# A change to a kernel

A Trainium2 kernel in Tile. Each change is traced through the code before it is run; then its result is given, and at the end why.

## The inputs

From the reference program:

~~~python
kernel_name = 'mk_gps_d2_gnn_r8_40cd40'
~~~

The reference program's inputs, by name, type and shape:

~~~text
x: float32 [1250, 512]
src: int32 [40000]
dst: int32 [40000]
edge_attr_8: float32 [40000, 8]
L0_gnn_Wq: float32 [512, 512]
L0_gnn_bq: float32 [512]
L0_gnn_Wk: float32 [512, 512]
L0_gnn_bk: float32 [512]
L0_gnn_Wv: float32 [512, 512]
L0_gnn_bv: float32 [512]
L0_gnn_Wo: float32 [512, 512]
L0_gnn_bo: float32 [512]
L0_gnn_ln_att_g: float32 [512]
L0_gnn_ln_att_b: float32 [512]
L0_gnn_ln_ff_g: float32 [512]
L0_gnn_ln_ff_b: float32 [512]
L0_gnn_W1: float32 [1024, 512]
L0_gnn_b1: float32 [1024]
L0_gnn_W2: float32 [512, 1024]
L0_gnn_b2: float32 [512]
L0_mix_Wq: float32 [512, 8, 64]
L0_mix_bq: float32 [8, 64]
L0_mix_Wk: float32 [512, 8, 64]
L0_mix_bk: float32 [8, 64]
L0_mix_Wv: float32 [512, 8, 64]
L0_mix_bv: float32 [8, 64]
L0_mix_Wo: float32 [8, 64, 512]
L0_mix_bo: float32 [512]
L0_mix_ln1_scale: float32 [512]
L0_mix_ln1_bias: float32 [512]
L0_mix_W1: float32 [512, 256]
L0_mix_b1: float32 [256]
L0_mix_W2: float32 [256, 512]
L0_mix_b2: float32 [512]
L0_mix_ln2_scale: float32 [512]
L0_mix_ln2_bias: float32 [512]
L0_ffn_ln_g: float32 [512]
L0_ffn_ln_b: float32 [512]
L0_ffn_Wq: float32 [512, 512]
L0_ffn_Wk: float32 [512, 512]
L0_ffn_Wv: float32 [512, 512]
L0_ffn_Wo: float32 [512, 512]
L0_ffn_qn_g: float32 [64]
L0_ffn_kn_g: float32 [64]
L0_ffn_gate_W: float32 [512, 8]
L0_ffn_gate_b: float32 [8]
L0_ffn_W1: float32 [8, 512, 256]
L0_ffn_b1: float32 [8, 256]
L0_ffn_W2: float32 [8, 256, 512]
L0_ffn_b2: float32 [8, 512]
L1_gnn_W_gcn: float32 [512, 512]
L1_gnn_b_gcn: float32 [512]
L1_gnn_W_dense: float32 [512, 512]
L1_gnn_b_dense: float32 [512]
L1_mix_w_qkv: float32 [1536, 512]
L1_mix_w_proj: float32 [512, 512]
L1_mix_b_proj: float32 [512]
L1_mix_w_q: float32 [8, 64]
L1_mix_w_k: float32 [8, 64]
L1_ffn_w_q: float32 [512, 512]
L1_ffn_keys: float32 [8, 256, 2, 32]
L1_ffn_weight_down_embed: float32 [8192, 512]
L1_ffn_weight_up_embed: float32 [8192, 512]
~~~

## The kernel

This version passes the check below. Parts that the changes do not touch are left out, as marked.

~~~python
import math
from contextlib import ExitStack
import numpy as np
import concourse.bass as bass
import concourse.tile as tile
from concourse import mybir
from concourse.masks import make_identity
from concourse._compat import with_exitstack
F32 = mybir.dt.float32
BF16 = mybir.dt.bfloat16
I32 = mybir.dt.int32
U32 = mybir.dt.uint32
AF = mybir.ActivationFunctionType
OP = mybir.AluOpType
AX = mybir.AxisListType
PSUM = bass.MemoryType.PSUM
DRAM = bass.MemoryType.DRAM
SYNC = mybir.DependencyInfo(mybir.DependencyClass.Sync, mybir.DependencyReason.DATA)
P = 128
N = 1250
NP = 1280
NT = NP // P
TAIL = N - (NT - 1) * P
C = 512
KC = C // P
H = 8
D = C // H
E = 40000
EF = E // P
EC = EF + 1
EREM = E - EF * P
G = 8
CH = H + 1
NKEY = NP * NP
NG = -(-EC // G)
NROW = NKEY + (G + 1) * P
BIG = 1.0e30
LOWEST = -3.0e38
WSHIFT = 40.0
CHUNKS = ((0, 512), (512, 512), (1024, 256))
GROUPS = ((0, 4), (4, 4), (8, 2))
NEXP = 8
TOPK = 16
NKEYS = 256
COLS = {}
# ... lines 46 to 51 left out
NCOL = sum(n for _, n in COLS.values())
MIX_ROWS = ("mix_bk", "mix_bv", "mix_bo", "ln1_s", "ln1_b", "mix_b2", "ln2_s", "ln2_b")
GNN_ROWS = ("gnn_bv", "gnn_bo", "gnn_b2")
L1_ROWS = ("dense_b", "proj_b")
@with_exitstack
def tile_gps_layers(ctx: ExitStack, tc: tile.TileContext, a, out):
    nc = tc.nc
    const = ctx.enter_context(tc.tile_pool(name="const", bufs=1))
    s_psum = ctx.enter_context(ExitStack())
    psum = s_psum.enter_context(tc.tile_pool(name="psum", bufs=1, space=PSUM))
    dram = ctx.enter_context(tc.tile_pool(name="dram", bufs=1, space=DRAM))
    def ps_mm(shape=(P, 512), name="mm"):
        return psum.tile(list(shape), F32, tag="mm", bufs=4, name=name)
    def ps_acc(shape=(P, 512), name="acc"):
        return psum.tile(list(shape), F32, tag="acc", bufs=2, name=name)
    def ps_tr(shape=(P, 512), name="tr"):
        return psum.tile(list(shape), F32, tag="tr", bufs=2, name=name)
    ident = const.tile([P, P], F32, name="ident")
    make_identity(nc, ident)
    ones = const.tile([P, P], F32, name="ones")
    nc.vector.memset(ones, 1.0)
    diff = const.tile([P, P], F32, name="diff")
    nc.gpsimd.iota(diff, pattern=[[1, P]], base=0, channel_multiplier=-1,
                   allow_small_or_imprecise_dtypes=True)
    tri_t = const.tile([P, P], F32, name="tri_t")
    nc.vector.tensor_scalar(tri_t, diff, 0.0, None, op0=OP.is_ge)
    identb = const.tile([P, P], BF16, name="identb")
    nc.vector.tensor_copy(identb, ident)
    onesb = const.tile([P, P], BF16, name="onesb")
    nc.vector.memset(onesb, 1.0)
    cspread = const.tile([P, 2, P], F32, name="cspread")
# ... lines 83 to 87 left out
    cmask = const.tile([P, P], F32, name="cmask")
    nc.vector.tensor_scalar(cmask, diff, 0.0, -BIG, op0=OP.is_gt, op1=OP.mult)
    cols = const.tile([P, NCOL], F32, name="cols")
    nc.scalar.dma_start(cols, a["cols"])
    def col(name, j=0, n=1, p0=0, p1=P):
        c0 = COLS[name][0] + j
        return cols[p0:p1, c0:c0 + n]
    def rows_bc(pool, src, n, width=C, name="rows", eng=nc.sync):
        t = pool.tile([P, n, width], F32, name=name)
        eng.dma_start(t.rearrange("p r c -> p (r c)"),
                          bass.AP(tensor=src.tensor, offset=src.offset, ap=[[0, P], [1, n * width]]))
        return t
    def load_w(pool, name, kc, n, tag="w", bufs=None, eng=nc.sync):
        t = pool.tile([P, kc, n], F32, tag=tag, name=name, bufs=bufs)
        eng.dma_start(t, a[name].rearrange("(c p) o -> p c o", p=P))
        return t
    def rsqrt(pool, v, shape, eps, name, tag="rs"):
        w = pool.tile(shape, F32, tag=tag + "w", name=name + "w")
        nc.vector.tensor_scalar_add(w, v, eps)
        s = pool.tile(shape, F32, tag=tag + "s", name=name + "s")
        nc.scalar.activation(s, w, AF.Sqrt)
        r = pool.tile(shape, F32, tag=tag + "r", name=name + "r")
        nc.vector.reciprocal(r, s)
        nc.vector.tensor_mul(s, r, r)
        nc.vector.tensor_mul(s, s, w)
        nc.vector.tensor_scalar(s, s, -0.5, 1.5, op0=OP.mult, op1=OP.add)
        nc.vector.tensor_mul(r, r, s)
        return r
    def norm_stats(pool, x_t, eps, name):
        st = pool.tile([P, 6], F32, tag="ln_st", name=name + "st")
        nc.vector.bn_stats(st, x_t)
        mv = pool.tile([P, 2], F32, tag="ln_mv", name=name + "mv")
        nc.vector.bn_aggr(mv, st)
        return mv[:, 0:1], rsqrt(pool, mv[:, 1:2], [P, 1], eps, name)
    def norm(pool, dst, x_t, eps, name):
        m, r = norm_stats(pool, x_t, eps, name)
        nc.vector.tensor_scalar(dst, x_t, m, r, op0=OP.subtract, op1=OP.mult)
    def norm_affine(pool, dst, x_t, eps, g, b, name):
        m, r = norm_stats(pool, x_t, eps, name)
        nc.vector.scalar_tensor_tensor(dst, x_t, m, g, op0=OP.subtract, op1=OP.mult)
        nc.vector.scalar_tensor_tensor(dst, dst, r, b, op0=OP.mult, op1=OP.add)
    def transposed(dst, tiles, t, gain=None, shift=None):
        ps = ps_tr((P, KC, P))
        for c in range(KC):
            nc.tensor.transpose(ps[:, c, :], tiles[:, c * P:(c + 1) * P], ident)
        to = dst[:, :, t * P:(t + 1) * P]
        if gain is None:
            nc.any.tensor_copy(to, ps)
        else:
            for c in range(KC):
                nc.vector.tensor_scalar(to[:, c, :], ps[:, c, :], col(gain, c), col(shift, c),
                                        op0=OP.mult, op1=OP.add)
    def mm(ps, pairs):
        for i, (l, r) in enumerate(pairs):
            nc.tensor.matmul(ps, lhsT=l, rhs=r, start=i == 0, stop=i == len(pairs) - 1)
    def node_mm(ps, xT, t, w, n0=0, n1=C):
        mm(ps, [(xT[:, c, t * P:(t + 1) * P], w[:, c, n0:n1]) for c in range(xT.shape[1])])
    def chan_mm(ps, w, m, xT, c0, cn):
        mm(ps, [(w[:, c, m * P:(m + 1) * P], xT[:, c, c0:c0 + cn]) for c in range(xT.shape[1])])
    adj = dram.tile([NROW, CH], F32, name="adj")
    key_d = dram.tile([EC, P], F32, name="key_d")
    cnt_d = dram.tile([NP, NP], F32, name="cnt_d")
    q_d = dram.tile([P, KC, NP], F32, name="q_d")
    xm_d = dram.tile([NP, C], F32, name="xm_d")
    xb_d = dram.tile([NP, C], F32, name="xb_d")
    x1_d = dram.tile([NP, C], F32, name="x1_d")
    s_xn = ctx.enter_context(ExitStack())
    pxn = s_xn.enter_context(tc.tile_pool(name="xn", bufs=1, side="right"))
    xn = pxn.tile([P, NT, C], F32, tag="xn", name="xn")
    s_edge = ctx.enter_context(ExitStack())
    pe = s_edge.enter_context(tc.tile_pool(name="edge", bufs=1, side="right"))
    s_tmp = ctx.enter_context(ExitStack())
    ptmp = s_tmp.enter_context(tc.tile_pool(name="edgetmp", bufs=1, side="right"))
    zrow = ptmp.tile([P, 1800], F32, name="zrow")
# ... lines 162 to 168 left out
    def edge_column(name, src, width, dt, fill):
        t = ptmp.tile([P, EC, width] if width > 1 else [P, EC], dt, name=name)
        nc.vector.memset(t[:, EF], fill) if width > 1 else nc.vector.memset(t[:, EF:EC], fill)
        nc.scalar.dma_start(t[:, :EF], src[0:EF * P].rearrange(
            "(p j) k -> p j k" if width > 1 else "(p j) -> p j", j=EF))
        tail = src[EF * P:E]
        nc.scalar.dma_start(t[:EREM, EF] if width > 1 else t[:EREM, EF:EC],
                          tail if width > 1 else tail[:, None])
        return t
# ... lines 178 to 180 left out
    spare_i = pe.tile([P, G + 1], I32, name="spare_i")
    nc.gpsimd.iota(spare_i, pattern=[[P, G + 1]], base=NKEY, channel_multiplier=1)
    spare = pe.tile([P, G + 1], F32, name="spare")
    nc.vector.tensor_copy(spare, spare_i)
    key = pe.tile([P, EC], F32, name="key")
    srcf = pe.tile([P, EC], F32, name="srcf")
    nc.vector.tensor_copy(srcf, src_i)
    nc.vector.tensor_copy(key, dst_i)
    nc.vector.scalar_tensor_tensor(key, key, float(NP), srcf, op0=OP.mult, op1=OP.add)
# ... lines 190 to 195 left out
    for c0 in range(0, EC, P):
        cn = min(P, EC - c0)
        ps = ps_tr((P, P))
        nc.tensor.transpose(ps[:cn, :], key[:, c0:c0 + cn], ident)
        kt = ptmp.tile([P, P], F32, tag="kt", name="kt", bufs=2)
        nc.vector.tensor_copy(kt[:cn], ps[:cn, :])
        nc.scalar.dma_start(key_d[c0:c0 + cn, :], kt[:cn])
    mx = pe.tile([P, H], F32, name="mx")
    nc.vector.tensor_reduce(mx, wgt.rearrange("p j h -> p h j"), axis=AX.X, op=OP.max)
    ps = ps_tr((P, P))
    nc.tensor.transpose(ps[:H, :], mx, ident)
    mxt = pe.tile([H, 1], F32, name="mxt")
    nc.vector.tensor_reduce(mxt, ps[:H, :], axis=AX.X, op=OP.max)
    ps = ps_tr((P, P))
# ... lines 210 to 215 left out
    w3 = pe.tile([P, EC, W3], BF16, name="w3")
# ... lines 217 to 223 left out
    upto = pe.tile([P, G, P], BF16, name="upto")
# ... lines 225 to 227 left out
    pew = s_edge.enter_context(tc.tile_pool(name="edgew", bufs=2, side="right"))
    scattered = []
    def scatter_edges():
        for c0 in range(0, EC, G):
            g = min(G, EC - c0)
            kr = pew.tile([P, G * P], F32, name="kr")
# ... lines 234 to 236 left out
            cnt = pew.tile([P, G], F32, name="before")
            acc = ps_acc((P, G, W3), name="pairs")
            for c in range(g):
                n = (c + 1) * P
                eq = pew.tile([P, G * P], BF16, name="eq", bufs=3)
# ... lines 242 to 248 left out
            tot = pew.tile([P, G, CH], F32, name="tot", bufs=NG)
            nc.vector.tensor_reduce(tot[:, :g], acc[:, :g].rearrange("p c (t n) -> p c n t", t=3),
                                    axis=AX.X, op=OP.add)
            row = pew.tile([P, G], F32, name="row")
            nc.vector.scalar_tensor_tensor(row[:, :g], cnt[:, :g], 1.0, keyrel[:, c0:c0 + g],
                                           op0=OP.is_equal, op1=OP.mult)
            idx = pew.tile([P, G], I32, name="idx", bufs=NG)
            nc.vector.tensor_tensor(idx[:, :g], row[:, :g], spare[:, :g], op=OP.add)
            prev, cur = (scattered[-1] if scattered else []), []
            for c in range(g):
# ... lines 259 to 263 left out
                for x in prev:
                    tc.add_manual_dep(st.ins, x.ins.name, SYNC, reason="rows of groups may agree")
# ... lines 266 to 269 left out
    def pump(n):
        for _ in range(n):
            next(edges, None)
    with tc.tile_pool(name="mix", bufs=1) as pm, tc.tile_pool(name="mixw", bufs=2) as pw:
# ... lines 274 to 280 left out
        def row(name):
            return rows[:, MIX_ROWS.index(name), :]
        xnT = pm.tile([P, KC, NP], F32, tag="a", name="xnT")
        def load_x(t):
            x_t = pw.tile([P, C], F32, tag="x_t", name="x_t")
            if t == NT - 1:
                nc.vector.memset(x_t, 0.0)
                nc.sync.dma_start(x_t[:TAIL], a["x"][t * P:N, :])
            else:
                nc.sync.dma_start(x_t, a["x"][t * P:(t + 1) * P, :])
            return x_t
# ... lines 292 to 296 left out
        bqe = pm.tile([P, KC], F32, name="bqe")
# ... lines 298 to 300 left out
        kp = pm.tile([P, NT, C], F32, tag="b", name="kp")
        va = pm.tile([P, NT, H, D + 1], F32, tag="c", name="va")
# ... lines 303 to 314 left out
        qpT = pm.tile([P, KC, NP], F32, tag="d", name="qpT")
        for c0, cn in CHUNKS:
# ... lines 317 to 322 left out
        kv = pm.tile([P, KC, 2, D + 1], F32, name="kv")
# ... lines 324 to 337 left out
        h = pm.tile([P, NT, C], F32, tag="b", name="h")
        hT = pm.tile([P, KC, NP], F32, tag="a", name="hT")
        for t in range(NT):
            tc0 = slice(t * P, (t + 1) * P)
            at = pw.tile([P, H, D], F32, tag="at", name="at")
            rden = pw.tile([P, H], F32, tag="rden", name="rden")
# ... lines 344 to 351 left out
            aT = pw.tile([P, KC, P], F32, tag="aT", name="aT")
# ... lines 353 to 361 left out
        hid = pm.tile([P, 2, NP], F32, tag="c", name="hid")
        for c0, cn in CHUNKS:
# ... lines 364 to 368 left out
        for t in range(NT):
# ... lines 370 to 372 left out
            f = pw.tile([P, C], F32, tag="f", name="f")
# ... lines 374 to 379 left out
    def shift_row(pool, qt, mx):
        for i in range(2):
            ps = ps_tr((P, 4, P), name="shift")
            for j in range(4):
                nc.tensor.matmul(ps[D:D + 1, j, :], lhsT=mx[:, 4 * i + j:4 * i + j + 1], rhs=ident,
                                 start=True, stop=True)
            nc.scalar.activation(qt[D:D + 1, 4 * i:4 * i + 4, :], ps[D:D + 1], AF.Copy, scale=-1.0)
    def weighted_values(pool, qt, kT, va, groups, weigh, name):
        att = pool.tile([P, H, D], F32, tag="att", name=name)
        n_tiles = sum(n for _, n in groups)
        for i in range(2):
            acc = ps_acc((P, 4, D + 1), name="av")
            for j in range(4):
                hd = 4 * i + j
                done = 0
                for gi, (d0, dn) in enumerate(groups):
                    ps = ps_mm((P, 4, P), name="st")
                    for k in range(dn):
                        nc.tensor.matmul(ps[:, k, :], lhsT=kT[:, hd, (d0 + k) * P:(d0 + k + 1) * P],
                                         rhs=qt[:, hd, :], start=True, stop=True)
                    e = pool.tile([P, 4, P], F32, tag="e", name="e", bufs=3)
# ... lines 401 to 406 left out
            den = pool.tile([P, 4], F32, tag="den", name="den")
            nc.vector.tensor_copy(den, acc[:, :, D])
            nc.vector.scalar_tensor_tensor(den, den, 0.0, den, op0=OP.is_equal, op1=OP.add)
            rden = pool.tile([P, 4], F32, tag="rden", name="rden")
            nc.vector.reciprocal(rden, den)
            nc.vector.tensor_tensor(att[:, 4 * i:4 * i + 4, :], acc[:, :, :D],
                                    rden[:, :, None].to_broadcast([P, 4, D]), op=OP.mult)
        return att.rearrange("p h d -> p (h d)")
    def half(e):
        return slice(e * D, (e + 1) * D)
    s_gkv = ctx.enter_context(ExitStack())
    pg = s_gkv.enter_context(tc.tile_pool(name="gkv", bufs=1))
    kT = pg.tile([P, KC, NP], F32, name="kT")
    va = pg.tile([P, NT, C], F32, name="gva")
    with tc.tile_pool(name="gqkv", bufs=2) as pq:
# ... lines 422 to 425 left out
        zT = pq.tile([P, KC, NP], F32, name="zT", bufs=1)
        for t in range(NT):
            z = pq.tile([P, C], F32, tag="z", name="z")
            norm(pq, z, xn[:, t, :], 1e-5, "lnz")
            transposed(zT, z, t, "att_g", "att_b")
            xb = pq.tile([P, C], F32, tag="xb", name="xb")
            nc.vector.tensor_tensor(xb, xn[:, t, :], gbv[:, 1, :], op=OP.add)
            nc.scalar.dma_start(xb_d[t * P:(t + 1) * P, :], xb)
        for c0, cn in CHUNKS:
            for m in range(KC):
                ps = ps_mm()
                chan_mm(ps[:, :cn], wk, m, zT, c0, cn)
                nc.vector.tensor_scalar(kT[:, m, c0:c0 + cn], ps[:, :cn], col("gnn_bk", m), None, op0=OP.add)
                ps = ps_mm()
                chan_mm(ps[:, :cn], wq, m, zT, c0, cn)
                qs = pq.tile([P, 512], F32, tag="qs", name="qs", bufs=3)
                nc.scalar.activation(qs[:, :cn], ps[:, :cn], AF.Identity, bias=col("gnn_bq", m))
                nc.sync.dma_start(q_d[:, m, c0:c0 + cn], qs[:, :cn])
                pump(1)
        for t in range(NT):
            ps = ps_mm()
            node_mm(ps, zT, t, wv)
            nc.vector.tensor_tensor(va[:, t, :], ps, gbv[:, 0, :], op=OP.add)
# ... lines 449 to 453 left out
    SW = 256
    adj_v = adj[0:NKEY, :].rearrange("(d s) c -> d (s c)", s=NP)
    with (tc.tile_pool(name="gatt", bufs=1) as pa, tc.tile_pool(name="gattw", bufs=2) as pw,
          tc.tile_pool(name="gpsum", bufs=1, space=PSUM) as psum):
        def ps_pair(name):
            return psum.tile([P, 2, 512], F32, tag="pair", bufs=2, name=name)
        def ps_one(shape=(P, 512), dt=F32, name="one"):
            return psum.tile(list(shape), dt, tag="one", bufs=1, name=name)
        wo = load_w(pa, "gnn_WoT", KC, C)
        svs = [pa.tile([P, KC, 2, D], BF16, name=f"gsv{i}") for i in range(2)]
        for sv in svs:
            nc.gpsimd.memset(sv, 0.0)
        pick = pa.tile([P, 2, 32], F32, name="pick")
# ... lines 467 to 469 left out
        pid = pa.tile([P, 1], F32, name="pid")
        nc.gpsimd.iota(pid, pattern=[[0, 1]], base=0, channel_multiplier=1,
                       allow_small_or_imprecise_dtypes=True)
        spread = pa.tile([P, KC, P], F32, name="gspread")
        for m in range(KC):
            for e in range(2):
                hd = 2 * m + e
                nc.vector.tensor_scalar(spread[:, m, half(e)], pid.to_broadcast([P, D]),
                                        float(32 * (hd % 4) + hd // 4), None, op0=OP.is_equal)
        def load_slabs(s0):
            slabs = []
            for d in range(NT):
                sl = pw.tile([P, SW, CH], F32, tag="slab", name="slab", bufs=11)
                ld = nc.sync.dma_start(sl.rearrange("p s c -> p (s c)"),
                                       adj_v[d * P:(d + 1) * P, s0 * CH:(s0 + SW) * CH])
                for x in scattered[-1]:
                    tc.add_manual_dep(ld.ins, x.ins.name, SYNC, reason="all edges are in")
                slabs.append(sl)
            return slabs
        def find_max(s0, slabs):
            q = pw.tile([P, KC, SW], F32, tag="q", name="q")
            nc.scalar.dma_start(q, q_d[:, :, s0:s0 + SW])
            sh = pw.tile([P, KC, SW], BF16, tag="sh", name="sh")
            for i in range(SW // P):
                t = s0 // P + i
                mine = slice(i * P, (i + 1) * P)
                cnt = pa.tile([P, NP], F32, name="cnt")
                none = pw.tile([P, NP], BF16, tag="none", name="none")
                mxc = pw.tile([P, H, len(CHUNKS)], F32, tag="mxc", name="mxc")
                for g, (d0, dn) in enumerate(GROUPS):
                    ps = ps_one((P, 4, P), name="cntps")
                    for k in range(dn):
                        nc.tensor.transpose(ps[:, k, :], slabs[d0 + k][:, mine, H], ident)
                    to = slice(d0 * P, (d0 + dn) * P)
                    nc.scalar.copy(cnt[:, to], ps.rearrange("p d x -> p (d x)")[:, :dn * P])
                    nc.vector.tensor_scalar(none[:, to], cnt[:, to], 0.0, -BIG, op0=OP.is_equal, op1=OP.mult)
                    for m in range(KC):
                        st = ps_pair("sc")
# ... lines 508 to 510 left out
                        for e in range(2):
                            junk = pw.tile([P, 512], BF16, tag="junk", name="junk")
# ... lines 513 to 517 left out
                mx = pw.tile([P, H], F32, tag="mx", name="mx")
                nc.vector.tensor_reduce(mx, mxc, axis=AX.X, op=OP.max)
                nc.vector.scalar_tensor_tensor(mx, mx, -0.1 * BIG, mx, op0=OP.is_gt, op1=OP.mult)
                sv = svs[i]
                hi = sv[:, :, :, 0]
                mv = mx.rearrange("p (m e) -> p m e", m=KC)
                nc.vector.tensor_scalar_mul(hi, mv, -1.0)
                nc.vector.scalar_tensor_tensor(sv[:, :, :, 1], mv, -1.0, hi, op0=OP.mult, op1=OP.subtract)
                pt = ps_one((P, KC, P), BF16, "shT")
                for m in range(KC):
                    nc.tensor.transpose(pt[:, m, :], sv[:, m].rearrange("p e d -> p (e d)"), identb)
                nc.scalar.copy(sh[:, :, mine], pt)
            return q, sh
        def attend(s0, slabs, q, sh):
            avs = [psum.tile([P, 2, SW], F32, tag="av", bufs=2, name="av") for _ in range(2)]
            dn = psum.tile([P, SW], F32, tag="dn", bufs=1, name="dn")
            for d in range(0, NT, 2):
                for g in range(2):
                    exs = []
                    for i in range(2):
                        m = 2 * g + i
                        st = ps_pair("st")
                        for e in range(2):
                            nc.tensor.matmul(st[:, e, :], lhsT=onesb[half(e), :],
                                             rhs=sh[half(e), m, None, :].to_broadcast([D, 2, SW]),
                                             start=True, stop=False, skip_group_check=True)
                        for k in range(2):
# ... lines 545 to 549 left out
                        ex = pw.tile([P, 2, SW, 2], F32, tag="ex", name="ex", bufs=3)
                        nc.scalar.activation(ex.rearrange("p k s e -> p e (k s)"), st, AF.Exp, scale=0.125)
                        for k in range(2):
                            nc.vector.scalar_tensor_tensor(ex[:, k], ex[:, k], 2.0,
                                                           slabs[d + k][:, :, 2 * m:2 * m + 2],
                                                           op0=OP.min, op1=OP.mult)
                        exs.append(ex)
                    for i in range(2):
# ... lines 558 to 571 left out
            rd = pw.tile([P, SW], F32, tag="rd", name="rd")
            nc.scalar.copy(rd, dn)
            nc.vector.scalar_tensor_tensor(rd, rd, 0.0, rd, op0=OP.is_equal, op1=OP.add)
            nc.vector.reciprocal(rd, rd)
            attT = pa.tile([P, KC, SW], F32, name="attT")
            for m in range(KC):
                bc = ps_one(name="bc")
                nc.tensor.matmul(bc[:, :SW], lhsT=spread[:, m, :], rhs=rd, start=True, stop=True)
                bs = pw.tile([P, SW], F32, tag="bs", name="bs")
                nc.scalar.copy(bs, bc[:, :SW])
                nc.vector.tensor_tensor(attT[:, m, :], avs[m // 2][:, m % 2, :], bs, op=OP.mult)
            for i in range(SW // P):
                t = s0 // P + i
                x1 = pw.tile([P, C], F32, tag="x1", name="x1")
# ... lines 586 to 601 left out
    psum = s_psum.enter_context(tc.tile_pool(name="psum2", bufs=1, space=PSUM))
    pxn = ctx.enter_context(tc.tile_pool(name="xn2", bufs=1))
    X = ctx.enter_context(tc.tile_pool(name="X", bufs=1)).tile([P, NT, C], F32, name="X")
    with tc.tile_pool(name="gff", bufs=1) as pf, tc.tile_pool(name="gffw", bufs=2) as pw:
        w1 = load_w(pf, "gnn_W1T", KC, 1024, tag="w1")
        w2 = load_w(pf, "gnn_W2T", 8, C, tag="w2")
        zT = pf.tile([P, KC, NP], F32, name="zT2")
        for t in range(NT):
            nc.sync.dma_start(X[:, t, :], x1_d[t * P:(t + 1) * P, :])
            z = pw.tile([P, C], F32, tag="z", name="z")
            norm(pw, z, X[:, t, :], 1e-5, "lnf")
            transposed(zT, z, t, "ff_g", "ff_b")
        for c0, cn in CHUNKS:
            hT = pw.tile([P, 8, 512], F32, tag="hT", name="hT")
            for m in range(8):
                ps = ps_mm()
                chan_mm(ps[:, :cn], w1, m, zT, c0, cn)
                nc.scalar.activation(hT[:, m, :cn], ps[:, :cn], AF.Silu, bias=col("gnn_b1", m))
            for t in range(c0 // P, (c0 + cn) // P):
                xm = pw.tile([P, C], F32, tag="xm", name="xm", bufs=3)
                nc.scalar.dma_start(xm, xm_d[t * P:(t + 1) * P, :])
                ps = ps_mm()
                node_mm(ps, hT, t - c0 // P, w2)
                nc.vector.tensor_tensor(X[:, t, :], ps, X[:, t, :], op=OP.add)
                nc.vector.tensor_tensor(X[:, t, :], X[:, t, :], xm, op=OP.add)
    with tc.tile_pool(name="fy", bufs=1) as py:
        yT = py.tile([P, KC, NP], F32, name="yT")
        s_psum.close()
        with (tc.tile_pool(name="fatt", bufs=1) as pf, tc.tile_pool(name="fattw", bufs=2) as pw,
              tc.tile_pool(name="fpsum", bufs=1, space=PSUM) as psum):
            def ps_pair(name):
                return psum.tile([P, 2, 512], F32, tag="pair", bufs=2, name=name)
# ... lines 634 to 636 left out
            gains = pf.tile([P, 2], F32, name="gains")
# ... lines 638 to 641 left out
            hxT = pxn.tile([P, KC, NP], F32, tag="xn", name="hxT")
            qT = pf.tile([P, KC, NP], F32, name="fqT")
            kT = pf.tile([P, KC, NP], F32, name="fkT")
            va = pf.tile([P, NT, C], F32, name="fva")
            sh = pf.tile([P, KC, NP], BF16, name="fsh")
            svs = [pf.tile([P, KC, 2, D], BF16, name=f"fsv{i}") for i in range(2)]
            for sv in svs:
                nc.gpsimd.memset(sv, 0.0)
            def unit_heads(dst, t, w, gain, name):
                ps = psum.tile([P, C], F32, tag="mm", bufs=1, name="mm")
                node_mm(ps, hxT, t, w)
                sq = pw.tile([P, C], F32, tag="sq", name="sq")
                nc.scalar.activation(sq, ps, AF.Square)
                ss = pw.tile([P, H], F32, tag="ss", name="ss")
                nc.vector.tensor_reduce(ss, sq.rearrange("p (h d) -> p h d", h=H), axis=AX.X, op=OP.add)
                r = rsqrt(pw, ss, [P, H], 1e-12, name, tag="l2")
                u = pw.tile([P, H, D], F32, tag="u", name="u")
                nc.vector.tensor_tensor(u, ps.rearrange("p (h d) -> p h d", h=H),
                                        r[:, :, None].to_broadcast([P, H, D]), op=OP.mult)
                pt = ps_pair("ut")
                for m in range(KC):
                    nc.tensor.transpose(pt[:, 0, m * P:(m + 1) * P],
                                        u[:, 2 * m:2 * m + 2, :].rearrange("p h d -> p (h d)"), ident)
                nc.scalar.activation(dst[:, :, t * P:(t + 1) * P],
                                     pt[:, 0, :].rearrange("p (m n) -> p m n", m=KC), AF.Copy, scale=gain)
            for t in range(NT):
                z = pw.tile([P, C], F32, tag="z", name="z")
# ... lines 669 to 671 left out
                for c in range(KC):
                    nc.tensor.transpose(pt[:, 0, c * P:(c + 1) * P], z[:, c * P:(c + 1) * P], ident)
                for c in range(KC):
                    nc.vector.tensor_scalar(hxT[:, c, t * P:(t + 1) * P], pt[:, 0, c * P:(c + 1) * P],
                                            col("hx_g", c), col("hx_b", c), op0=OP.mult, op1=OP.add)
                ps = ps_pair("v")
                node_mm(ps[:, 0, :], hxT, t, wv)
                nc.scalar.copy(va[:, t, :], ps[:, 0, :])
                unit_heads(kT, t, wk, gains[:, 1:2], "kn")
                unit_heads(qT, t, wq, gains[:, 0:1], "qn")
            wo = load_w(pf, "L0_ffn_Wo", KC, C, bufs=3)
            def half(e):
                return slice(e * D, (e + 1) * D)
            def find_max(t):
                groups = [(k0, min(512, (t + 1) * P - k0)) for k0 in range(0, (t + 1) * P, 512)]
                ng = len(groups) + 1
                mxc = pw.tile([P, H, ng], F32, tag=f"mxc{ng}", name="mxc")
                for m in range(KC):
                    for i, (k0, kn) in enumerate(groups):
# ... lines 691 to 694 left out
                        last = i == len(groups) - 1
                        n = kn - P if last else kn
                        if n:
                            nc.vector.tensor_reduce(mxc[:, 2 * m:2 * m + 2, i], st[:, :, :n],
                                                    axis=AX.X, op=OP.max)
                        if last:
                            for e in range(2):
                                junk = pw.tile([P, P], BF16, tag="junk", name="junk")
                                for x in ([ng - 1] if n else [i, ng - 1]):
                                    nc.vector.tensor_tensor_reduce(
                                        out=junk, in0=st[:, e, n:kn], in1=cmask, scale=1.0, scalar=LOWEST,
                                        op0=OP.add, op1=OP.max, accum_out=mxc[:, 2 * m + e, x:x + 1])
                mx = pw.tile([P, H], F32, tag="mx", name="mx")
# ... lines 708 to 711 left out
                nc.vector.tensor_scalar_mul(hi, mv, -1.0)
                nc.vector.scalar_tensor_tensor(sv[:, :, :, 1], mv, -1.0, hi, op0=OP.mult, op1=OP.subtract)
                pt = psum.tile([P, KC, P], BF16, tag="mm", bufs=1, name="shT")
                for m in range(KC):
                    nc.tensor.transpose(pt[:, m, :], sv[:, m].rearrange("p e d -> p (e d)"), identb)
                nc.scalar.copy(sh[:, :, t * P:(t + 1) * P], pt)
            def attend(c0, cn):
                attT = pw.tile([P, KC, 512], F32, tag="attT", name="attT", bufs=1)
                jn = (c0 + cn) // P
                for g in range(2):
                    av = [psum.tile([P, 512], F32, tag="av", bufs=2, name="av") for _ in range(2)]
                    dn = psum.tile([P, 512], F32, tag="dn", bufs=1, name="dn")
                    for j in range(jn):
# ... lines 725 to 727 left out
                        for i in range(2):
# ... lines 729 to 736 left out
                            ex = pw.tile([P, 2, 512], F32, tag="ex", name="ex", bufs=4)
                            nc.scalar.activation(ex[:, :, :n], st[:, :, :n], AF.Exp, scale=0.125)
                            if s0 == j * P:
                                nc.vector.scalar_tensor_tensor(
                                    ex[:, :, :P], ex[:, :, :P], 2.0,
                                    tri_t[:, None, :].to_broadcast([P, 2, P]), op0=OP.min, op1=OP.mult)
                            es.append(ex)
                        to = slice(s0 - c0, cn)
                        for i in range(2):
                            for e in range(2):
# ... lines 747 to 749 left out
                        for i in range(2):
                            for e in range(2):
                                r = 64 * i + 32 * e
                                nc.tensor.matmul(dn[r:r + 32, to], lhsT=ones[:, :32], rhs=es[i][:, e, :n],
                                                 start=j == 0, stop=j == jn - 1)
                    rd = pw.tile([P, 512], F32, tag="rd", name="rd")
                    nc.vector.reciprocal(rd[:, :cn], dn[:, :cn])
                    for i in range(2):
                        bc = psum.tile([P, 512], F32, tag="mm", bufs=1, name="bc")
                        nc.tensor.matmul(bc[:, :cn], lhsT=cspread[:, i, :], rhs=rd[:, :cn],
                                         start=True, stop=True)
                        bs = pw.tile([P, 512], F32, tag="bs", name="bs")
                        nc.scalar.copy(bs[:, :cn], bc[:, :cn])
                        nc.vector.tensor_tensor(attT[:, 2 * g + i, :cn], av[i][:, :cn], bs[:, :cn], op=OP.mult)
                for m in range(KC):
                    ps = ps_pair("y")
# ... lines 766 to 771 left out
        psum = s_psum.enter_context(tc.tile_pool(name="psum2", bufs=1, space=PSUM))
        with tc.tile_pool(name="moe", bufs=1) as pf, tc.tile_pool(name="moew", bufs=2) as pw:
            gw = load_w(pf, "L0_ffn_gate_W", KC, NEXP, tag="gw")
            gb = rows_bc(pf, a["L0_ffn_gate_b"], 1, NEXP, name="gb")
            eb2 = pf.tile([NEXP, C], F32, name="eb2")
            nc.sync.dma_start(eb2, a["L0_ffn_b2"])
            gate = pf.tile([P, NT, NEXP], F32, name="gate")
            for t in range(NT):
                ps = ps_tr((P, NEXP))
                node_mm(ps, yT, t, gw, 0, NEXP)
                nc.vector.tensor_tensor(gate[:, t, :], ps, gb[:, 0, :], op=OP.add)
            gr = pf.tile([P, NT], F32, name="gr")
            nc.vector.tensor_reduce(gr, gate, axis=AX.X, op=OP.max)
            nc.vector.tensor_tensor(gate, gate, gr[:, :, None].to_broadcast([P, NT, NEXP]), op=OP.subtract)
            nc.scalar.activation(gate, gate, AF.Exp)
            nc.vector.tensor_reduce(gr, gate, axis=AX.X, op=OP.add)
            nc.vector.reciprocal(gr, gr)
            nc.vector.tensor_tensor(gate, gate, gr[:, :, None].to_broadcast([P, NT, NEXP]), op=OP.mult)
            for t in range(NT):
                ps = ps_tr((P, P))
                nc.tensor.transpose(ps[:NEXP, :], gate[:, t, :], ident)
                gT = pw.tile([NEXP, P], F32, tag="gT", name="gT")
                nc.any.tensor_copy(gT, ps[:NEXP, :])
                ps = ps_mm()
                nc.tensor.matmul(ps, lhsT=gT, rhs=eb2, start=True, stop=True)
                nc.vector.tensor_tensor(X[:, t, :], X[:, t, :], ps, op=OP.add)
            for e in range(NEXP):
                w1 = pw.tile([P, KC, 256], F32, tag="w1", name="w1", bufs=3)
                nc.sync.dma_start(w1, a["L0_ffn_W1"][e].rearrange("(c p) o -> p c o", p=P))
                w2 = pw.tile([P, 2, C], F32, tag="w2", name="w2", bufs=3)
                nc.sync.dma_start(w2, a["L0_ffn_W2"][e].rearrange("(c p) o -> p c o", p=P))
                for c0, cn in CHUNKS:
                    hT = pw.tile([P, 2, 512], F32, tag="hT", name="hT", bufs=3)
                    for m in range(2):
                        ps = ps_mm()
                        chan_mm(ps[:, :cn], w1, m, yT, c0, cn)
                        nc.scalar.activation(hT[:, m, :cn], ps[:, :cn], AF.Gelu_apprx_tanh,
                                             bias=col("moe_b1", 2 * e + m))
                    for t in range(c0 // P, (c0 + cn) // P):
                        ps = ps_mm()
                        node_mm(ps, hT, t - c0 // P, w2)
                        nc.vector.scalar_tensor_tensor(X[:, t, :], ps, gate[:, t, e:e + 1], X[:, t, :],
                                                       op0=OP.mult, op1=OP.add)
    with tc.tile_pool(name="l1", bufs=1) as pl, tc.tile_pool(name="l1w", bufs=2) as pw:
        brow = rows_bc(pl, a["l1_rows"], len(L1_ROWS), name="l1rows")
        adjT = pl.tile([P, NT, NP], F32, name="adjT")
        for t in range(NT):
            nc.scalar.dma_start(adjT[:, t, :], cnt_d[t * P:(t + 1) * P, :])
        wg = load_w(pl, "gcn_WgT", KC, C, bufs=3)
        wd = load_w(pl, "L1_gnn_W_dense", KC, C, bufs=3)
        xs = pxn.tile([P, NT, C], F32, tag="xn", name="xs")
        xT = pl.tile([P, KC, NP], F32, name="l1xT")
        for t in range(NT):
            norm(pw, xs[:, t, :], X[:, t, :], 1e-5, "ln1")
            transposed(xT, xs[:, t, :], t)
        wgd = pl.tile([P, KC, C], F32, name="wgd")
        for m in range(KC):
            ps = ps_mm()
            mm(ps, [(wg[:, c, m * P:(m + 1) * P], wd[:, c, :]) for c in range(KC)])
            nc.any.tensor_copy(wgd[:, m, :], ps)
        ps = ps_mm()
        mm(ps, [(col("gcn_b", c).to_broadcast([P, P]), wd[:, c, :]) for c in range(KC)])
        bsum = pl.tile([P, C], F32, name="bsum")
        nc.vector.tensor_tensor(bsum, ps, brow[:, 0, :], op=OP.add)
        nc.vector.tensor_tensor(bsum, bsum, brow[:, 1, :], op=OP.add)
        wqn = load_w(pl, "l1_Wq", KC, C, bufs=3)
        wqt = load_w(pl, "l1_WqT", KC, C, tag="wqt")
        wkn = load_w(pl, "l1_Wk", KC, C, bufs=3)
        wkt = load_w(pl, "l1_WkT", KC, C, bufs=3)
        def by_head(v, name):
            bd = pw.tile([P, KC, H], F32, tag="bd", name=name)
            nc.vector.memset(bd, 0.0)
            for j in range(KC):
                for e in range(2):
                    p = slice(e * D, (e + 1) * D)
                    nc.vector.tensor_copy(bd[p, j, 2 * j + e:2 * j + e + 1], v[p, j:j + 1])
            return bd
        def pooled(v, wn, wt, name):
            bd = by_head(v, name + "bd")
            ps = ps_tr((P, KC, H))
            for m in range(KC):
                mm(ps[:, m, :], [(wn[:, c, m * P:(m + 1) * P], bd[:, c, :]) for c in range(KC)])
            wf = pw.tile([P, KC, H], F32, tag="wf", name="wf")
            nc.any.tensor_copy(wf, ps)
            lg = pl.tile([H, NP], F32, tag="lg", name="lg")
            for c0, cn in CHUNKS:
                ps = ps_mm()
                mm(ps[:H, :cn], [(wf[:, c, :], xT[:, c, c0:c0 + cn]) for c in range(KC)])
                nc.scalar.activation(lg[:, c0:c0 + cn], ps[:H, :cn], AF.Copy, scale=D ** -0.5)
            m_ = pw.tile([H, 1], F32, tag="sm", name="sm")
            nc.vector.tensor_reduce(m_, lg[:, :N], axis=AX.X, op=OP.max, negate=True)
            s_ = pw.tile([H, 1], F32, tag="ssum", name="ssum")
# ... lines 864 to 866 left out
            al = pw.tile([P, NT, H], F32, tag="al", name="al")
            ps = ps_tr((P, NT, H))
            for t in range(NT):
                nc.tensor.transpose(ps[:, t, :], lg[:, t * P:(t + 1) * P], ident[:H, :H])
            nc.any.tensor_copy(al, ps)
            ps = ps_tr((P, KC, H))
            for c in range(KC):
                for t in range(NT):
                    n = TAIL if t == NT - 1 else P
                    nc.tensor.matmul(ps[:, c, :], lhsT=xs[:n, t, c * P:(c + 1) * P], rhs=al[:n, t, :],
                                     start=t == 0, stop=t == NT - 1)
            xa = pw.tile([P, KC, H], F32, tag="xa", name="xa")
            nc.any.tensor_copy(xa, ps)
            ps = ps_tr((P, KC, H))
            for m in range(KC):
                mm(ps[:, m, :], [(wt[:, c, m * P:(m + 1) * P], xa[:, c, :]) for c in range(KC)])
            g = pl.tile([P, KC], F32, name=name)
            for j in range(KC):
                for e in range(2):
                    p = slice(e * D, (e + 1) * D)
                    nc.vector.tensor_copy(g[p, j:j + 1], ps[p, j, 2 * j + e:2 * j + e + 1])
            return g
        gq = pooled(col("l1_wq", 0, 4), wqn, wqt, "gq")
        nc.vector.tensor_mul(gq, gq, col("l1_wk", 0, 4))
        gk = pooled(gq, wkn, wkt, "gk")
        wvn = load_w(pl, "l1_Wv", KC, C, bufs=3)
        wpt = load_w(pl, "l1_WpT", KC, C, bufs=3)
        for c in range(KC):
            nc.vector.tensor_scalar_mul(wpt[:, c, :], wpt[:, c, :], gk[:, c:c + 1])
        wf = wqt
        for m in range(KC):
            ps = ps_mm()
            mm(ps, [(wvn[:, c, m * P:(m + 1) * P], wpt[:, c, :]) for c in range(KC)])
            nc.vector.tensor_tensor(wf[:, m, :], ps, wqt[:, m, :], op=OP.add)
        for t in range(NT):
            nc.vector.tensor_tensor(adjT[:, t, t * P:(t + 1) * P], adjT[:, t, t * P:(t + 1) * P], ident,
                                    op=OP.add)
        dinv = pl.tile([P, NP], F32, name="dinv")
        cn = NP // 5
        for c0 in range(0, NP, cn):
            ps = ps_mm()
            mm(ps[:, :cn], [(ones, adjT[:, t, c0:c0 + cn]) for t in range(NT)])
            r = rsqrt(pw, ps[:, :cn], [P, cn], 0.0, "deg", tag="deg")
            nc.any.tensor_copy(dinv[:, c0:c0 + cn], r)
        dcol = pl.tile([P, NT], F32, name="dcol")
        ps = ps_tr((P, NT))
        for t in range(NT):
            nc.tensor.transpose(ps[:, t:t + 1], dinv[0:1, t * P:(t + 1) * P], ident[0:1, 0:1])
        nc.any.tensor_copy(dcol, ps)
        for t in range(NT):
            nc.vector.tensor_scalar_mul(xs[:, t, :], xs[:, t, :], dcol[:, t:t + 1])
        agT = pl.tile([P, KC, NP], F32, name="agT")
        for c0, cn in CHUNKS:
            for m in range(KC):
                ps = ps_mm()
                mm(ps[:, :cn], [(xs[:, t, m * P:(m + 1) * P], adjT[:, t, c0:c0 + cn]) for t in range(NT)])
                nc.vector.tensor_tensor(agT[:, m, c0:c0 + cn], ps[:, :cn], dinv[:, c0:c0 + cn], op=OP.mult)
        for t in range(NT):
            tc0 = slice(t * P, (t + 1) * P)
            ps = ps_mm()
            mm(ps, [(xT[:, c, tc0], wf[:, c, :]) for c in range(KC)]
               + [(agT[:, c, tc0], wgd[:, c, :]) for c in range(KC)])
            nc.vector.tensor_tensor(X[:, t, :], X[:, t, :], ps, op=OP.add)
            nc.vector.tensor_tensor(X[:, t, :], X[:, t, :], bsum, op=OP.add)
    with tc.tile_pool(name="peer", bufs=1) as pl, tc.tile_pool(name="peerw", bufs=2) as pw:
        wq = load_w(pl, "L1_ffn_w_q", KC, C, tag="wq")
        keys = load_w(pl, "peer_keys", 2, NKEYS, tag="keys")
        down = load_w(pl, "peer_down", KC, NKEYS, tag="down")
        up = load_w(pl, "peer_up", 2, C, tag="up")
        qscale = float(1.0 / np.sqrt(1.0 + 1e-5))
        for t in range(NT):
            z = pw.tile([P, C], F32, tag="z", name="z")
            norm(pw, z, X[:, t, :], 1e-5, "lnp")
            xT = pw.tile([P, KC, P], F32, tag="xT", name="xT")
            transposed(xT, z, 0)
            ps = ps_mm((P, KC, P))
            for m in range(KC):
                chan_mm(ps[:, m, :], wq, m, xT, 0, P)
            qT = pw.tile([P, KC, P], F32, tag="qT", name="qT")
            nc.scalar.activation(qT, ps, AF.Copy, scale=qscale)
            v = pw.tile([P, H, TOPK], F32, tag="v", name="v")
            ix = pw.tile([P, H, TOPK], U32, tag="ix", name="ix")
            for hd in range(H):
                p = slice((hd % 4) * 32, (hd % 4 + 1) * 32)
                ps = ps_mm((P, NKEYS), name="sim")
                nc.tensor.matmul(ps, lhsT=qT[p, hd // 4, :], rhs=keys[p, hd // 4, :], start=True, stop=True)
                sim = pw.tile([P, NKEYS], F32, tag="sim", name="sim", bufs=3)
                nc.scalar.copy(sim, ps)
                rest = pw.tile([P, NKEYS], F32, tag="rest", name="rest", bufs=3)
                nc.vector.max(v[:, hd, 0:8], sim)
# ... lines 957 to 960 left out
            ixf = pw.tile([P, H, TOPK], F32, tag="ixf", name="ixf")
            nc.vector.tensor_copy(ixf, ix)
            sc = pw.tile([P, H, TOPK, TOPK], F32, tag="sc", name="sc")
            nc.vector.tensor_tensor(sc, v[:, :, :, None].to_broadcast([P, H, TOPK, TOPK]),
                                    ixf[:, :, None, :].to_broadcast([P, H, TOPK, TOPK]), op=OP.add)
            wsum = pw.tile([P, NKEYS], F32, tag="wsum", name="wsum")
            for hd in range(H):
                s = sc[:, hd].rearrange("p a b -> p (a b)")
                top = pw.tile([P, 2, 8], F32, tag="top", name="top")
                r1 = pw.tile([P, NKEYS], F32, tag="rest", name="r1", bufs=3)
# ... lines 971 to 974 left out
                nm = pw.tile([P, 1], F32, tag="nm", name="nm")
                nc.vector.tensor_scalar_mul(nm, top[:, 0, 0:1], -1.0)
                ex = pw.tile([P, NKEYS], F32, tag="ex", name="ex")
                nc.scalar.activation(ex, s, AF.Exp, bias=nm)
                den = pw.tile([P, 1], F32, tag="den", name="den")
                nc.vector.scalar_tensor_tensor(ex, r1, LOWEST, ex, op0=OP.is_equal, op1=OP.mult,
                                               accum_out=den)
                nc.vector.reciprocal(den, den)
                if hd == 0:
                    nc.vector.tensor_scalar_mul(wsum, ex, den)
                else:
                    nc.vector.scalar_tensor_tensor(wsum, ex, den, wsum, op0=OP.mult, op1=OP.add)
            ps = ps_mm((P, NKEYS), name="act")
            node_mm(ps, qT, 0, down, 0, NKEYS)
            ge = pw.tile([P, NKEYS], F32, tag="ge", name="ge")
            nc.scalar.activation(ge, ps, AF.Gelu_apprx_tanh)
            nc.vector.tensor_mul(ge, ge, wsum)
            ps = ps_tr((P, 2, P))
            for c in range(2):
                nc.tensor.transpose(ps[:, c, :], ge[:, c * P:(c + 1) * P], ident)
            gT = pw.tile([P, 2, P], F32, tag="gT", name="gT")
            nc.any.tensor_copy(gT, ps)
            ps = ps_mm()
            node_mm(ps, gT, 0, up)
            o = pw.tile([P, C], F32, tag="o", name="o")
            nc.vector.tensor_tensor(o, ps, X[:, t, :], op=OP.add)
            n = TAIL if t == NT - 1 else P
            nc.sync.dma_start(out[t * P:t * P + n, :], o[:n])
def laid_out(i):
    def t(x):
        return np.ascontiguousarray(np.asarray(x).T)
    def chan(x):
        return t(np.asarray(x).reshape(-1, P))
    def half(x):
        y = np.zeros((P, 1), np.float32)
        y[:D, 0] = x
        return y
    cols = {
# ... lines 1013 to 1017 left out
        "qn_g": half(i["L0_ffn_qn_g"]), "kn_g": half(i["L0_ffn_kn_g"]),
        "moe_b1": chan(i["L0_ffn_b1"]), "gcn_b": chan(i["L1_gnn_b_gcn"]),
        "l1_wq": chan(i["L1_mix_w_q"]), "l1_wk": chan(i["L1_mix_w_k"]),
    }
# ... lines 1022 to 1049 left out
def kernel(**inputs):
    import concourse.bacc as bacc
    from concourse.bass_utils import run_bass_kernel_spmd
    nc = bacc.Bacc("TRN2", target_bir_lowering=False, num_devices=1)
    arrays = laid_out(inputs)
    a = {k[3:]: nc.dram_tensor(k, v.shape, mybir.dt.from_np(v.dtype), kind="ExternalInput").ap()
         for k, v in arrays.items()}
    out = nc.dram_tensor("out", (N, C), F32, kind="ExternalOutput").ap()
    with tile.TileContext(nc) as tc:
        tile_gps_layers(tc, a, out)
    r = run_bass_kernel_spmd(nc, [arrays], core_ids=[0])
    return np.asarray(r.results[0]["out"])
~~~

## The check

Each version is built for the chip and then run in the instruction-level simulator with its race detector on. The run must end, and the outputs must be finite and agree with the reference within bounds. A version can fail by a data race, a semaphore race, a deadlock, NaN or inf, wrong values, a read of memory that it has not written, or a refusal by the build. The simulator fills memory that was never written with NaN and refuses most reads of bytes that still belong to an earlier tile. Tile gives a tile its slot at its first write; tiles of one tag take their slots in the order in which the code first writes them, while other ready work may be reordered; a deadlock over slots is found when the kernel is built.

## Change 1, to the kernel above

~~~diff
--- before.py
+++ after.py
@@ -824,16 +824,17 @@
         for t in range(NT):
             norm(pw, xs[:, t, :], X[:, t, :], 1e-5, "ln1")
             transposed(xT, xs[:, t, :], t)
-        wgd = pl.tile([P, KC, C], F32, name="wgd")
-        for m in range(KC):
-            ps = ps_mm()
-            mm(ps, [(wg[:, c, m * P:(m + 1) * P], wd[:, c, :]) for c in range(KC)])
-            nc.any.tensor_copy(wgd[:, m, :], ps)
-        ps = ps_mm()
-        mm(ps, [(col("gcn_b", c).to_broadcast([P, P]), wd[:, c, :]) for c in range(KC)])
-        bsum = pl.tile([P, C], F32, name="bsum")
-        nc.vector.tensor_tensor(bsum, ps, brow[:, 0, :], op=OP.add)
-        nc.vector.tensor_tensor(bsum, bsum, brow[:, 1, :], op=OP.add)
+        for t in range(NT):
+            nc.vector.tensor_tensor(adjT[:, t, t * P:(t + 1) * P], adjT[:, t, t * P:(t + 1) * P], ident,
+                                    op=OP.add)
+        ps = ps_tr((P, NT))
+        for d in range(NT):
+            mm(ps[:, d:d + 1], [(adjT[:, t, d * P:(d + 1) * P], ones[:, 0:1]) for t in range(NT)])
+        deg = pl.tile([P, NT], F32, name="deg")
+        nc.vector.tensor_copy(deg, ps)
+        dcol = rsqrt(pl, deg, [P, NT], 0.0, "dcol", tag="deg")
+        for t in range(NT):
+            nc.vector.tensor_scalar_mul(adjT[:, t, :], adjT[:, t, :], dcol[:, t:t + 1])
         wqn = load_w(pl, "l1_Wq", KC, C, bufs=3)
         wqt = load_w(pl, "l1_WqT", KC, C, tag="wqt")
         wkn = load_w(pl, "l1_Wk", KC, C, bufs=3)
@@ -855,7 +856,7 @@
             nc.any.tensor_copy(wf, ps)
             lg = pl.tile([H, NP], F32, tag="lg", name="lg")
             for c0, cn in CHUNKS:
-                ps = ps_mm()
+                ps = ps_acc()
                 mm(ps[:H, :cn], [(wf[:, c, :], xT[:, c, c0:c0 + cn]) for c in range(KC)])
                 nc.scalar.activation(lg[:, c0:c0 + cn], ps[:H, :cn], AF.Copy, scale=D ** -0.5)
             m_ = pw.tile([H, 1], F32, tag="sm", name="sm")
@@ -869,12 +870,15 @@
             for t in range(NT):
                 nc.tensor.transpose(ps[:, t, :], lg[:, t * P:(t + 1) * P], ident[:H, :H])
             nc.any.tensor_copy(al, ps)
+            ps = ps_acc()
+            for t in range(NT):
+                n = TAIL if t == NT - 1 else P
+                nc.tensor.matmul(ps[:H], lhsT=al[:n, t, :], rhs=xs[:n, t, :], start=t == 0, stop=t == NT - 1)
+            xh = pw.tile([H, C], F32, tag="xh", name="xh")
+            nc.scalar.copy(xh, ps[:H])
             ps = ps_tr((P, KC, H))
             for c in range(KC):
-                for t in range(NT):
-                    n = TAIL if t == NT - 1 else P
-                    nc.tensor.matmul(ps[:, c, :], lhsT=xs[:n, t, c * P:(c + 1) * P], rhs=al[:n, t, :],
-                                     start=t == 0, stop=t == NT - 1)
+                nc.tensor.transpose(ps[:, c, :], xh[:, c * P:(c + 1) * P], ident[:H, :H])
             xa = pw.tile([P, KC, H], F32, tag="xa", name="xa")
             nc.any.tensor_copy(xa, ps)
             ps = ps_tr((P, KC, H))
@@ -898,36 +902,33 @@
             ps = ps_mm()
             mm(ps, [(wvn[:, c, m * P:(m + 1) * P], wpt[:, c, :]) for c in range(KC)])
             nc.vector.tensor_tensor(wf[:, m, :], ps, wqt[:, m, :], op=OP.add)
-        for t in range(NT):
-            nc.vector.tensor_tensor(adjT[:, t, t * P:(t + 1) * P], adjT[:, t, t * P:(t + 1) * P], ident,
-                                    op=OP.add)
-        dinv = pl.tile([P, NP], F32, name="dinv")
-        cn = NP // 5
-        for c0 in range(0, NP, cn):
-            ps = ps_mm()
-            mm(ps[:, :cn], [(ones, adjT[:, t, c0:c0 + cn]) for t in range(NT)])
-            r = rsqrt(pw, ps[:, :cn], [P, cn], 0.0, "deg", tag="deg")
-            nc.any.tensor_copy(dinv[:, c0:c0 + cn], r)
-        dcol = pl.tile([P, NT], F32, name="dcol")
-        ps = ps_tr((P, NT))
-        for t in range(NT):
-            nc.tensor.transpose(ps[:, t:t + 1], dinv[0:1, t * P:(t + 1) * P], ident[0:1, 0:1])
-        nc.any.tensor_copy(dcol, ps)
-        for t in range(NT):
-            nc.vector.tensor_scalar_mul(xs[:, t, :], xs[:, t, :], dcol[:, t:t + 1])
         agT = pl.tile([P, KC, NP], F32, name="agT")
         for c0, cn in CHUNKS:
             for m in range(KC):
                 ps = ps_mm()
                 mm(ps[:, :cn], [(xs[:, t, m * P:(m + 1) * P], adjT[:, t, c0:c0 + cn]) for t in range(NT)])
-                nc.vector.tensor_tensor(agT[:, m, c0:c0 + cn], ps[:, :cn], dinv[:, c0:c0 + cn], op=OP.mult)
+                nc.any.tensor_copy(agT[:, m, c0:c0 + cn], ps[:, :cn])
+        wgd = pl.tile([P, KC, C], F32, name="wgd")
+        for m in range(KC):
+            ps = ps_mm()
+            mm(ps, [(wg[:, c, m * P:(m + 1) * P], wd[:, c, :]) for c in range(KC)])
+            nc.any.tensor_copy(wgd[:, m, :], ps)
+        ps = ps_mm()
+        mm(ps, [(col("gcn_b", c).to_broadcast([P, P]), wd[:, c, :]) for c in range(KC)])
+        bsum = pl.tile([P, C], F32, name="bsum")
+        nc.vector.tensor_tensor(bsum, ps, brow[:, 0, :], op=OP.add)
+        nc.vector.tensor_tensor(bsum, bsum, brow[:, 1, :], op=OP.add)
+        for t in range(NT):
+            tc0 = slice(t * P, (t + 1) * P)
+            nc.vector.tensor_tensor(X[:, t, :], X[:, t, :], bsum, op=OP.add)
+            ps = ps_mm()
+            mm(ps, [(agT[:, c, tc0], wgd[:, c, :]) for c in range(KC)])
+            nc.vector.scalar_tensor_tensor(X[:, t, :], ps, dcol[:, t:t + 1], X[:, t, :], op0=OP.mult, op1=OP.add)
         for t in range(NT):
             tc0 = slice(t * P, (t + 1) * P)
             ps = ps_mm()
-            mm(ps, [(xT[:, c, tc0], wf[:, c, :]) for c in range(KC)]
-               + [(agT[:, c, tc0], wgd[:, c, :]) for c in range(KC)])
+            mm(ps, [(xT[:, c, tc0], wf[:, c, :]) for c in range(KC)])
             nc.vector.tensor_tensor(X[:, t, :], X[:, t, :], ps, op=OP.add)
-            nc.vector.tensor_tensor(X[:, t, :], X[:, t, :], bsum, op=OP.add)
     with tc.tile_pool(name="peer", bufs=1) as pl, tc.tile_pool(name="peerw", bufs=2) as pw:
         wq = load_w(pl, "L1_ffn_w_q", KC, C, tag="wq")
         keys = load_w(pl, "peer_keys", 2, NKEYS, tag="keys")
~~~

### Trace

1. The diff, hunk by hunk.
 - Hunk 1 moves `wgd` and `bsum` down. In their place it puts the identity addition into `adjT`, the degree sums in a `tr` PSUM tile of [128, 10], `deg`, `dcol = rsqrt(pl, ...)` (tags degw, degs, degr) and a row scaling of `adjT`.
 - Hunk 2 makes the logits of `pooled` use tag `acc` instead of `mm`.
 - Hunk 3 builds the pooled sum as [8, 512] in an `acc` tile, copies it to `xh`, and transposes it into a `tr` tile.
 - Hunk 4 removes `dinv`, the old `dcol` and the scaling of `xs`. `agT` becomes a plain copy, `wgd` and `bsum` follow it, and the final sum becomes two loops.

2. Degree sums. `mm(ps[:, d:d + 1], ...)` has lhsT [128 sources, 128 destinations] and rhs `ones[:, 0:1]`, so M = 128 and N = 1. For d = 0 ten matmuls run, t = 0 with start and t = 9 with stop; then d = 1, and so on to d = 9. Does the start of d = 1 spoil column 0? The Trainium skill's PSUM page states that `first_mm` clears the bits of the bank, not its data. Group 0 is finished by then, and TensorE matmuls complete in program order. It closes. All 40 bytes per partition are written before `nc.vector.tensor_copy(deg, ps)`.

3. Zero degree? The identity is added to each diagonal block first, for t = 0 to 9, so padded rows have at least 1 if their counts are finite zeros; the counts come from `cnt_d`, whose writing lines are left out. The old code took the same sums from the same source. `rsqrt` reads `deg` in SBUF with shape [128, 10], and its result stays in tag degr, which no other tile in `pl` takes. It closes.

4. Normalization algebra. `adjT[:, t, :]` has its partitions scaled by the source factor. The old code scaled `xs` by the same factor, and the product over sources is equal. The destination factor used to multiply columns of `agT`; now it multiplies rows of `agT·wgd` through `dcol[:, t:t + 1]`. Per destination these agree, and `bsum` is added outside the factor in both. The degree is read before `adjT` is scaled, in code order, and the accesses are tracked. It closes.

5. Pooled values. `ps[:H]` gets lhsT `al[:n, t, :]` (n by 8) and rhs `xs[:n, t, :]` (n by 512), with n = 128 for t = 0 to 8 and 98 for t = 9. The output is 8 by 512 fp32, exactly one bank. `xh` is [8, 512], and each transpose takes 8 by 128 to 128 by 8 with `ident[:H, :H]`. Both `pooled` calls see an unscaled `xs`, as before. The softmax lines are left out and untouched. It closes.

6. Space. `xh` costs 2 x 2048 bytes. Gone are `dinv` (5120 bytes) and three tags of [128, 256] fp32 in `pw` (2 x 3 x 1024 bytes). SBUF shrinks. PSUM tags mm 4, acc 2 and tr 2 make 8 banks, which fits.

7. Weight slots. `load_w` has the default tag "w", and in `pl` with `bufs=3` it gives, in code order: wg, wd, wqn, wkn, wkt, wvn, wpt. `wqt` has its own tag. So seven tiles share three slots. The first three loads fill them: wg, wd, wqn. In the old code `wgd` and the `gcn_b` product read wg and wd early, so both slots came free before the pooling. Where are those reads now? They are `(wg[:, c, m * P:(m + 1) * P], wd[:, c, :])` after the `agT` loop, behind everything that uses wkn, wkt, wvn and wpt.

8. If slots rotate strictly, wkn waits for wg at once. Suppose instead that any free slot serves:
 - wqn is last read by the wf matmuls of the first `pooled`, so wkn can take its slot.
 - wkn is last read by the same lines of the second `pooled`, so wkt can follow.
 - wkt is read by `mm(ps[:, m, :], [(wt[...], xa[...])...])`, so wvn can follow once that is done.
 - wpt now needs a slot. The three are held by wg, wd and wvn.

9. Can wvn release? Its only reads are `mm(ps, [(wvn[:, c, m * P:(m + 1) * P], wpt[:, c, :]) ...])`, which also read wpt. So it cannot go before wpt is loaded.

10. Can wg or wd release by reordering? The `wgd` matmuls depend only on loaded weights, so their data is ready early. Their output is `ps = ps_mm()`, tag `mm`, four slots. Tiles of one tag are first written in code order. After hunk 2 the `mm` tiles of this block are: four for `wf` (reading wvn and wpt), twelve for `agT`, four for `wgd`, one for `bsum`. The first `wgd` tile is seventeenth, behind the four `wf` tiles. Free `mm` banks do not help, because the order is the obstacle.

11. Does moving the logits to `acc` avoid this? It removes the six logit tiles of the two `pooled` calls from the `mm` order, but the `wf` loop between them and `wgd` still says `ps = ps_mm()`. The cycle remains: the load of wpt waits for a release of wg, wd or wvn; wg and wd wait for the `wgd` matmuls; those wait for the first write of the `wf` tiles; and that reads wpt. With strict rotation the same ring closes earlier, at wkn, through `gk` and the scaled wpt.

12. Remaining places. `nc.vector.scalar_tensor_tensor(X[:, t, :], ps, dcol[:, t:t + 1], X[:, t, :], ...)` has one PSUM tensor input and one in SBUF, which is legal. `nc.any.tensor_copy(agT..., ps[:, :cn])` reads PSUM on an engine that may. The last loop adds `xT·wf` to `X` after the first loop, in tracked order. Nothing here fails.

13. Weighing. The arithmetic and shapes hold. The one fault is the slot ring over tag "w" with three buffers, crossed with the order of tag `mm`; it holds whichever free slot is chosen. The forecast is that scheduling finds no instruction able to free a slot, and the build reports a deadlock.

Verdict before the run: it deadlocks (chance of passing: 5 in 100).

### Result

The version deadlocked.

~~~text
DeadlockException: Deadlock detected!
Tile l1_WpT_13592 (needed by I-13593, InstDMACopy from kernel.py::102) is waiting for a slot of tag 'w' of pool 'l1' (bufs=3); all of that tag's slots are held by L1_gnn_W_dense_13008, gcn_WgT_13006, l1_Wv_13590.
If the tiles on a line above must be live at the same time, raise bufs= for their tag or give some of them another tag.
  line 1059, in kernel: with tile.TileContext(nc) as tc:
~~~

## Trying a fix

Steps 8 to 11 found this: the message's `l1_WpT_13592` waits for tag 'w' (bufs=3) while `L1_gnn_W_dense_13008`, `gcn_WgT_13006` and `l1_Wv_13590` hold it. Loading wg and wd after wpt breaks the ring and leaves `wgd` where the change put it.

~~~diff
--- before.py
+++ after.py
@@ -818,6 +818,4 @@
         for t in range(NT):
             nc.scalar.dma_start(adjT[:, t, :], cnt_d[t * P:(t + 1) * P, :])
-        wg = load_w(pl, "gcn_WgT", KC, C, bufs=3)
-        wd = load_w(pl, "L1_gnn_W_dense", KC, C, bufs=3)
         xs = pxn.tile([P, NT, C], F32, tag="xn", name="xs")
         xT = pl.tile([P, KC, NP], F32, name="l1xT")
@@ -903,4 +901,6 @@
             mm(ps, [(wvn[:, c, m * P:(m + 1) * P], wpt[:, c, :]) for c in range(KC)])
             nc.vector.tensor_tensor(wf[:, m, :], ps, wqt[:, m, :], op=OP.add)
+        wg = load_w(pl, "gcn_WgT", KC, C, bufs=3)
+        wd = load_w(pl, "L1_gnn_W_dense", KC, C, bufs=3)
         agT = pl.tile([P, KC, NP], F32, name="agT")
         for c0, cn in CHUNKS:
~~~

The order becomes wqn, wkn, wkt, wvn, wpt, wg, wd. The first three fill the slots; the two `pooled` calls release them for wvn, wpt and wg. The `wf` matmuls then release wvn and wpt, so wd fits before `wgd` reads it. Buffer counts and space stay the same. The remaining risk is a numerical fault in the rearranged normalization, hidden until now by the build; the algebra appears sound. Chance of passing: 93 in 100.

The patched version passed the check.

The run confirms the cure for the check; the patched version was not run on a chip. The ring is gone, and the moved `wgd` and `bsum` lines, the two final loops and the other hunks stay as the change wrote them. What it gives up is an early load: wg and wd now wait for slots released during the pooling and `wf` work. The hunks passed together; none was tested alone.

## Why change 1 failed

The deciding rule is the stated order of first writes within a tag, applied to two tags at once: the weight loads and the PSUM tiles written by the matmuls that would release them. Before the change, the `wgd` and `bsum` tiles preceded those of `wf` in the "mm" order, so wg and wd could be released before wpt needed a slot.

On a chip. The build stops while the instructions are being ordered, so no program exists and nothing reaches a chip.

The trace in hindsight. The forecast was right. Steps 7 to 10 decided it, and step 11 joined them into the ring. Step 10's list of the block's `mm` tiles is incomplete: it omits the twenty of the two final loops over `t`, which come after the `wgd` and `bsum` tiles and so do not change the ring.

The result settles the doubt left open in step 8 between strict rotation and any free slot: the build stopped at the load of wpt with wg and wd still held, as the free-slot reading predicts, not at wkn. The patched version keeps the arithmetic and shapes cleared in steps 2 to 5 and 12, so its pass supports them. The counts from `cnt_d` in step 3 and the softmax in step 5 rest on left-out lines.

To carry over. When the readers of a tile in a shared, fully used tag are moved later, list which loads of that tag now come before those readers. Then check whether those readers must wait, through their inputs or through the order of their output tiles' tag, for work that needs a load left without a slot.
